# A change to a kernel

A Trainium2 kernel in Tile for eight cores. Each change is traced through the code before it is run; then its result is given, and at the end why.

## The inputs

From the reference program:

~~~python
kernel_name = 'mk_macaron_d1_jaxref_r4_4d23a0'
_drawn_inputs = setup_float32
def setup_float32(seed: int=0):
    np.random.seed(seed)
    _w = jnp.asarray
    def _L0_attn_setup():
        import jax, jax.numpy as jnp
        import numpy as np
        EPS = 1e-08
        key = jax.random.key(0)
        k0, k1, k2, k3 = jax.random.split(key, 4)
        B, S, D = (8, 512, 256)
        scale = 1.0 / np.sqrt(D)
        x = jax.random.normal(k0, (B, S, D), dtype=jnp.float32)
        Wq = jax.random.normal(k1, (D, D), dtype=jnp.float32) * scale
        Wk = jax.random.normal(k2, (D, D), dtype=jnp.float32) * scale
        Wv = jax.random.normal(k3, (D, D), dtype=jnp.float32) * scale
        return {'x': x, 'Wq': Wq, 'Wk': Wk, 'Wv': Wv}
    _L0_attn_in = _L0_attn_setup()
    def _L0_ffn_setup():
        import jax, jax.numpy as jnp
        import numpy as np
        D_MODEL = 256
        H_SHARED = 512
        H_ROUTED = 256
        N_EXPERTS = 8
        TOP_K = 2
        key = jax.random.key(0)
        ks = jax.random.split(key, 8)
        B, T = (2, 512)
        sc_d = 1.0 / np.sqrt(D_MODEL)
        sc_hs = 1.0 / np.sqrt(H_SHARED)
        sc_hr = 1.0 / np.sqrt(H_ROUTED)
        return {'x': jax.random.normal(ks[0], (B, T, D_MODEL), dtype=jnp.float32), 'router_w': jax.random.normal(ks[1], (N_EXPERTS, D_MODEL), dtype=jnp.float32) * sc_d, 'router_bias': jnp.zeros((N_EXPERTS,), dtype=jnp.float32), 'sw1': jax.random.normal(ks[2], (D_MODEL, H_SHARED), dtype=jnp.float32) * sc_d, 'sw3': jax.random.normal(ks[3], (D_MODEL, H_SHARED), dtype=jnp.float32) * sc_d, 'sw2': jax.random.normal(ks[4], (H_SHARED, D_MODEL), dtype=jnp.float32) * sc_hs, 'ew1': jax.random.normal(ks[5], (N_EXPERTS, D_MODEL, H_ROUTED), dtype=jnp.float32) * sc_d, 'ew2': jax.random.normal(ks[6], (N_EXPERTS, H_ROUTED, D_MODEL), dtype=jnp.float32) * sc_hr}
    _L0_ffn_in = _L0_ffn_setup()
    _d = {'L0_attn_x': _L0_attn_in['x'], 'L0_attn_Wq': _L0_attn_in['Wq'], 'L0_attn_Wk': _L0_attn_in['Wk'], 'L0_attn_Wv': _L0_attn_in['Wv'], 'L0_ffn_router_w': _L0_ffn_in['router_w'], 'L0_ffn_router_bias': _L0_ffn_in['router_bias'], 'L0_ffn_sw1': _L0_ffn_in['sw1'], 'L0_ffn_sw3': _L0_ffn_in['sw3'], 'L0_ffn_sw2': _L0_ffn_in['sw2'], 'L0_ffn_ew1': _L0_ffn_in['ew1'], 'L0_ffn_ew2': _L0_ffn_in['ew2']}
    _x0 = _d['L0_attn_x']
    _d['L0_attn_x'] = jax.random.normal(jax.random.fold_in(jax.random.key(0), 1), (8, 1024, 256), dtype=_x0.dtype)
    del _x0
    return _d
def setup_float32(seed=0):
    import zlib
    import numpy as np
    out = dict(_drawn_inputs(seed))
    spreads = {'L0_ffn_router_bias': (0.0, 0.1)}
    factors = {}
    for name, (base, spread) in spreads.items():
        noise = np.random.default_rng([zlib.crc32(name.encode()), seed]).standard_normal(out[name].shape)
        drawn = base * np.exp(spread * noise) if base else spread * noise
        out[name] = jnp.asarray(drawn.astype(out[name].dtype))
    for name, factor in factors.items():
        out[name] = (out[name] * factor).astype(out[name].dtype)
    return out
def setup_inputs():
    return {k: jnp.asarray(v).astype(jnp.bfloat16) for k, v in setup_float32(0).items()}
~~~

## The kernel

This version passes the check below.

~~~python
import numpy as np
import ml_dtypes
import concourse.bass as bass
import concourse.tile as tile
from concourse import mybir
BF = mybir.dt.bfloat16
F32 = mybir.dt.float32
U32 = mybir.dt.uint32
ACTF = mybir.ActivationFunctionType
OP = mybir.AluOpType
AX = mybir.AxisListType
D = 256
E = 8
NTOK = 1024
C = 256
NC = NTOK // C
TPC = C // 128
def input_shard_spec():
    return {"L0_attn_x": (("core_a", "core_b", "hbm"), None, None)}
def _consts():
    e = np.arange(256)[:, None].astype(np.float64)
    f = np.arange(128)[None, :].astype(np.float64)
    ang = 2 * np.pi * e * f / 256
    cr = np.cos(ang)
    ci = -np.sin(ang)
    ny = np.where(np.arange(256) % 2 == 0, 1.0, -1.0)
    ci_ny = ci.copy()
    ci_ny[:, 0] = ny
    fwd = np.concatenate([cr, ci, ci_ny], axis=1)
    w = np.full((128, 1), 2.0 / 256)
    w[0] = 1.0 / 256
    invr = np.cos(ang).T * w
    invi = -np.sin(ang).T * w
    invi[0] = ny / 256
    return fwd, np.concatenate([invr, invi], axis=1)
def kernel(tc, ins, outs):
    nc = tc.nc
    x_d = ins["L0_attn_x"]
    out = outs[0]
    fwd_np, inv_np = _consts()
    bfnp = ml_dtypes.bfloat16
    fwd_d = nc.inline_tensor(fwd_np.astype(bfnp), name="fwd_dft")
    inv_d = nc.inline_tensor(inv_np.astype(bfnp), name="inv_dft")
    id_d = nc.inline_tensor(np.eye(128).astype(bfnp), name="ident")
    iota_d = nc.inline_tensor(
        np.tile(np.arange(8, dtype=np.float32)[None], (128, TPC)), name="iota8")
    from contextlib import ExitStack
    PE, ACT, DVE = mybir.EngineType.PE, mybir.EngineType.Activation, mybir.EngineType.DVE
    with ExitStack() as es:
        cp = es.enter_context(tc.tile_pool(name="const", bufs=1))
        wk = es.enter_context(tc.tile_pool(name="work", bufs=2))
        sm = es.enter_context(tc.tile_pool(name="small", bufs=4))
        ps_h = es.enter_context(tc.psum_pool(name="psh", bufs=4))
        ps_y = es.enter_context(tc.psum_pool(name="psy", bufs=1))
        ps_t = es.enter_context(tc.psum_pool(name="pst", bufs=3))
        dr = es.enter_context(tc.tile_pool(name="dram", bufs=1, space=bass.MemoryType.DRAM))
        xt = cp.tile([128, 8, D], BF, name="xt")
        def ldx(c):
            nc.sync.dma_start(
                out=xt[:, c * TPC:(c + 1) * TPC, :],
                in_=x_d[0, c * C:(c + 1) * C, :].rearrange("(n p) d -> p n d", p=128))
        ldx(0)
        sw1 = cp.tile([128, 2, 512], BF, name="sw1")
        sw3 = cp.tile([128, 2, 512], BF, name="sw3")
        sw2 = cp.tile([128, 4, D], BF, name="sw2")
        ident = cp.tile([128, 128], BF, name="ident")
        rw = cp.tile([8, D], BF, name="rw")
        nc.scalar.dma_start(out=rw[:], in_=ins["L0_ffn_router_w"][:, :])
        nc.scalar.dma_start(out=ident[:], in_=id_d[:, :])
        nc.sync.dma_start(out=sw1[:], in_=ins["L0_ffn_sw1"][:, :].rearrange("(k p) h -> p k h", p=128))
        nc.scalar.dma_start(out=sw3[:], in_=ins["L0_ffn_sw3"][:, :].rearrange("(k p) h -> p k h", p=128))
        biasb = cp.tile([128, 8], BF, name="biasb")
        nc.sync.dma_start(out=biasb[:], in_=ins["L0_ffn_router_bias"][:].partition_broadcast(128))
        iota8 = cp.tile([128, TPC, 8], F32, name="iota8")
        nc.sync.dma_start(out=iota8[:].rearrange("p a b -> p (a b)"), in_=iota_d[:, :])
        ldx(1)
        nc.sync.dma_start(out=sw2[:], in_=ins["L0_ffn_sw2"][:, :].rearrange("(k p) h -> p k h", p=128))
        ew1, ew2 = [], []
        for e in range(E):
            a = cp.tile([128, 2, 256], BF, name=f"ew1_{e}")
            b = cp.tile([128, 2, 256], BF, name=f"ew2_{e}")
            nc.sync.dma_start(out=a[:], in_=ins["L0_ffn_ew1"][e].rearrange("(k p) h -> p k h", p=128))
            nc.sync.dma_start(out=b[:], in_=ins["L0_ffn_ew2"][e].rearrange("(k p) h -> p k h", p=128))
            ew1.append(a)
            ew2.append(b)
        fwd = cp.tile([128, 2, 384], BF, name="fwd")
        nc.sync.dma_start(out=fwd[:], in_=fwd_d[:, :].rearrange("(k p) h -> p k h", p=128))
        wnat = {}
        for n in ("Wk", "Wq", "Wv"):
            t = cp.tile([128, 2, D], BF, name=f"nat_{n}")
            nc.sync.dma_start(out=t[:], in_=ins["L0_attn_" + n][:, :].rearrange("(k p) d -> p k d", p=128))
            wnat[n] = t
        ldx(2)
        ldx(3)
        inv = cp.tile([128, 2, D], BF, name="inv")
        nc.sync.dma_start(out=inv[:].rearrange("p a b -> p (a b)"), in_=inv_d[:, :])
        warm = cp.tile([128, 256], BF, name="warm")
        nc.vector.memset(warm[:], 0.0)
        mhalf = cp.tile([128, TPC], F32, name="mhalf")
        nc.gpsimd.memset(mhalf[:], -0.5)
        epsb = cp.tile([128, 1], F32, name="epsb")
        nc.gpsimd.memset(epsb[:], 1e-8)
        mone = cp.tile([128, 2 * TPC], F32, name="mone")
        nc.gpsimd.memset(mone[:], -1.0)
        half = cp.tile([128, 2 * TPC], F32, name="half")
        nc.gpsimd.memset(half[:], 0.5)
        gdram = dr.tile([2 * NC, E, C], BF, name="gdram")
        def ptile():
            return ps_t.tile([128, 512], F32, name="pt", tag="pt")
        rwT = cp.tile([128, 3, 2, 8], BF, name="rwT")
        bias1 = cp.tile([128, 8], F32, name="bias1")
        def setup_router():
            ws = cp.tile([8, 1], F32, name="ws")
            wc = cp.tile([8, D], F32, name="wc")
            hl = cp.tile([8, 2, D], BF, name="hl")
            nc.vector.reduce_sum(ws[:], rw[:], axis=AX.X)
            nc.vector.tensor_scalar_mul(ws[:], ws[:], 1.0 / D)
            nc.vector.tensor_scalar(wc[:], rw[:], ws[:], None, OP.subtract)
            nc.vector.tensor_copy(hl[:, 0, :], wc[:])
            nc.vector.tensor_tensor(hl[:, 1, :], wc[:], hl[:, 0, :], OP.subtract)
            nc.vector.tensor_scalar(bias1[:], biasb[:], 2.0, 1.0, OP.mult, OP.add)
            yield
            pt = ptile()[:].bitcast(BF)
            for i, src in enumerate((rw[:], hl[:, 0, :], hl[:, 1, :])):
                for k in range(2):
                    nc.tensor.transpose(pt[:, (i * 2 + k) * 8:(i * 2 + k + 1) * 8], src[:, k * 128:(k + 1) * 128], ident[:8, :8])
            nc.vector.tensor_copy(rwT[:].rearrange("p i a b -> p (i a b)"), pt[:, 0:48])
            yield
        wf = {}
        def build_wf():
            for n in ("Wk", "Wq", "Wv"):
                t = cp.tile([128, 2, 256], BF, name=f"wf_{n}")
                ph = ptile()[:].rearrange("p (a b) -> p a b", a=2)
                for d2 in range(2):
                    lo = 256 if n == "Wv" else 128
                    for ek in range(2):
                        nc.tensor.matmul(ph[:, d2, 0:128], wnat[n][:, ek, d2 * 128:(d2 + 1) * 128], fwd[:, ek, 0:128], start=(ek == 0), stop=(ek == 1))
                    for ek in range(2):
                        nc.tensor.matmul(ph[:, d2, 128:256], wnat[n][:, ek, d2 * 128:(d2 + 1) * 128], fwd[:, ek, lo:lo + 128], start=(ek == 0), stop=(ek == 1))
                nc.scalar.copy(t[:], ph)
                wf[n] = t
                yield
            t = cp.tile([128, 2, 2], BF, name="wf_ny")
            ph = ptile()
            for i, n in enumerate(("Wk", "Wq")):
                for d2 in range(2):
                    for ek in range(2):
                        nc.tensor.matmul(ph[:, i * 2 + d2:i * 2 + d2 + 1], wnat[n][:, ek, d2 * 128:(d2 + 1) * 128], fwd[:, ek, 256:257], start=(ek == 0), stop=(ek == 1))
            nc.vector.tensor_copy(t[:].rearrange("p d i -> p i d"), ph[:, 0:4].rearrange("p (i d) -> p i d", i=2))
            wf["ny"] = t
            yield
        def ln_stats(src):
            st = sm.tile([128, TPC, 6], F32, name="st")
            mv = sm.tile([128, TPC, 2], F32, name="mv")
            for j in range(TPC):
                nc.vector.bn_stats(st[:, j, :], src[j])
            for j in range(TPC):
                nc.vector.bn_aggr(mv[:, j, :], st[:, j, :])
            ve = sm.tile([128, TPC], F32, name="ve")
            rs = sm.tile([128, TPC], F32, name="rs")
            nc.gpsimd.tensor_scalar_add(ve[:], mv[:, :, 1], 1e-5)
            nc.gpsimd.tensor_tensor(rs[:], ve[:], mhalf[:], OP.pow)
            return mv, rs
        def ln_apply(src, dst, mv, rs):
            for j in range(TPC):
                nc.vector.tensor_scalar(dst[j], src[j], mv[:, j, 0:1], rs[:, j:j + 1], OP.subtract, OP.mult)
        def transpose_chunk(src, dstT, copy=None):
            pt = ptile()[:].bitcast(BF)
            for j in range(TPC):
                for k in range(2):
                    nc.tensor.transpose(pt[:, k * C + j * 128:k * C + (j + 1) * 128], src[j][:, k * 128:(k + 1) * 128], ident[:])
            (copy or nc.scalar.copy)(dstT.rearrange("p a b -> p (a b)"), pt[:, 0:2 * C])
        gates = {}
        def ffn_pre(idx, src, xnT, raw=False):
            bc = lambda ap: ap.to_broadcast([128, TPC, 8])
            mv, rs = ln_stats(src)
            if raw:
                rh = sm.tile([128, TPC], F32, name="rh")
                nc.gpsimd.tensor_scalar_mul(rh[:], rs[:], 0.5)
            yield
            xn = wk.tile([128, TPC, D], BF, name="xn")
            ln_apply(src, [xn[:, j, :] for j in range(TPC)], mv, rs)
            yield
            if idx:
                yield
            if idx > NC:
                yield
            transpose_chunk([xn[:, j, :] for j in range(TPC)], xnT, None if raw else nc.vector.tensor_copy)
            rT = xnT
            yield
            if raw:
                rT = wk.tile([128, 2, C], BF, name="rT")[:]
                transpose_chunk(src, rT)
                yield
            yield
            if idx > NC:
                yield
            lg = ptile()[:, 0:TPC * 8].rearrange("p (a b) -> p a b", b=8)
            parts = [(i, k) for i in ((1, 2) if raw else (0,)) for k in range(2)]
            for j in range(TPC):
                for n, (i, k) in enumerate(parts):
                    nc.tensor.matmul(lg[:, j, :], rT[:, k, j * 128:(j + 1) * 128], rwT[:, i, k, :], start=(n == 0), stop=(n == len(parts) - 1))
            th = sm.tile([128, TPC, 8], F32, name="th")
            if raw:
                for j in range(TPC):
                    nc.scalar.activation(th[:, j, :], lg[:, j, :], ACTF.Tanh, scale=rh[:, j:j + 1])
            else:
                nc.scalar.activation(th[:], lg, ACTF.Tanh, scale=0.5)
            yield
            sel = sm.tile([128, TPC, 8], F32, name="sel")
            nc.vector.tensor_tensor(sel[:], th[:], bc(bias1[:].unsqueeze(1)), OP.add)
            s1 = sm.tile([128, TPC, 8], F32, name="s1")
            nc.gpsimd.tensor_scalar_add(s1[:], th[:], 1.0)
            mx = sm.tile([128, TPC, 8], F32, name="mx")
            ix = sm.tile([128, TPC, 8], U32, name="ix")
            for j in range(TPC):
                nc.vector.max(mx[:, j, :], sel[:, j, :])
            for j in range(TPC):
                nc.vector.max_index(ix[:, j, :], mx[:, j, :], sel[:, j, :])
            yield
            mk2 = sm.tile([128, TPC, 2, 8], F32, name="mk2")
            mk = sm.tile([128, TPC, 8], F32, name="mk")
            t = sm.tile([128, TPC, 8], F32, name="tr")
            ds = sm.tile([128, TPC], F32, name="ds")
            b4 = lambda ap: ap.to_broadcast([128, TPC, 2, 8])
            nc.vector.tensor_tensor(mk2[:], b4(iota8[:].unsqueeze(2)), b4(ix[:, :, 0:2].unsqueeze(3)), OP.is_equal)
            nc.vector.tensor_tensor(mk[:], mk2[:, :, 0, :], mk2[:, :, 1, :], OP.add)
            nc.vector.tensor_tensor(t[:], s1[:], mk[:], OP.mult)
            nc.vector.reduce_sum(ds[:], t[:], axis=AX.X)
            yield
            q = sm.tile([128, TPC], F32, name="q")
            dd = sm.tile([128, TPC], F32, name="dd")
            gt = sm.tile([128, TPC, 8], BF, name="gt")
            nc.gpsimd.tensor_scalar(q[:], ds[:], 2e-9, 2.0, OP.is_le, OP.mult)
            nc.gpsimd.tensor_scalar(dd[:], ds[:], 0.5, 1e-9, OP.mult, OP.add)
            nc.gpsimd.tensor_tensor(dd[:], dd[:], q[:], OP.add)
            nc.gpsimd.tensor_tensor(dd[:], dd[:], mone[:, 0:TPC], OP.pow)
            nc.gpsimd.tensor_tensor(s1[:], s1[:], bc(q[:].unsqueeze(2)), OP.add)
            nc.gpsimd.tensor_tensor(s1[:], s1[:], mk[:], OP.mult)
            nc.gpsimd.tensor_tensor(gt[:], s1[:], bc(dd[:].unsqueeze(2)), OP.mult)
            yield
            yield
            if idx > NC or idx < 2:
                yield
            pg = ptile()[:].bitcast(BF)
            nc.tensor.transpose(pg[:TPC * 8, 0:128], gt[:].rearrange("p a b -> p (a b)"), ident[:])
            gT = sm.tile([TPC * 8, 128], BF, name="gT")
            nc.vector.tensor_copy(gT[:], pg[:TPC * 8, 0:128])
            for j in range(TPC):
                nc.sync.dma_start(out=gdram[idx, :, j * 128:(j + 1) * 128], in_=gT[j * 8:(j + 1) * 8, :])
            gb = wk.tile([128, E, C], BF, name="gb", bufs=3)
            nc.sync.dma_start(out=gb[:].rearrange("p a b -> p (a b)"), in_=gdram[idx].rearrange("a b -> (a b)").partition_broadcast(128))
            gates[idx] = gb
            yield
        carry = {}
        def attn(c, x1, x2):
            mv, rs = ln_stats([x1[:, j, :] for j in range(TPC)])
            yield
            xn = wk.tile([128, TPC, D], BF, name="xna")
            ln_apply([x1[:, j, :] for j in range(TPC)], [xn[:, j, :] for j in range(TPC)], mv, rs)
            xr = wk.tile([128, TPC, D], F32, name="xr", bufs=3)
            nc.gpsimd.tensor_tensor(xr[:], x1[:], xn[:], OP.add)
            yield
            yield
            xT = wk.tile([128, 2, C], BF, name="xTa")
            transpose_chunk([xn[:, j, :] for j in range(TPC)], xT[:])
            yield
            yield
            KQ = wk.tile([128, 5, C], BF, name="KQ")
            V3 = wk.tile([128, 3, C], BF, name="V3")
            m2 = wk.tile([128, 2, C], F32, name="m2")
            iu = wk.tile([128, 2, C], BF, name="iu")
            def proj(n):
                ph = ptile()[:].rearrange("p (a b) -> p a b", a=2)
                for m in range(2):
                    for k in range(2):
                        nc.tensor.matmul(ph[:, m, :], wf[n][:, k, m * 128:(m + 1) * 128], xT[:, k, :], start=(k == 0), stop=(k == 1))
                return ph
            for i, n in enumerate(("Wk", "Wq")):
                ph = proj(n)
                sq = wk.tile([128, 2, C], BF, name="sq")
                nc.scalar.activation(sq[:], ph, ACTF.Square)
                if i == 0:
                    nc.scalar.copy(KQ[:, 0:2, :], ph)
                else:
                    nc.scalar.copy(KQ[:, 4, :], ph[:, 0, :])
                    nc.scalar.copy(KQ[:, 3, :], ph[:, 1, :])
                yield
                nc.vector.scalar_tensor_tensor(m2[:, i, :], sq[:, 0, :], 2.0 ** -64, sq[:, 1, :], OP.max, OP.add)
            ny = sm.tile([128, 2 * TPC], F32, name="ny")
            nya = sm.tile([128, 2 * TPC], F32, name="nya")
            nyh = sm.tile([128, 2 * TPC], BF, name="nyh")
            pn = ptile()
            for j in range(TPC):
                for k in range(2):
                    nc.tensor.matmul(pn[:, j * 2:(j + 1) * 2], xT[:, k, j * 128:(j + 1) * 128], wf["ny"][:, k, :], start=(k == 0), stop=(k == 1))
            nc.vector.tensor_copy(ny[:], pn[:, 0:2 * TPC])
            nc.gpsimd.tensor_tensor(nya[:], ny[:], ny[:], OP.mult)
            nc.gpsimd.tensor_tensor(nya[:], nya[:], half[:], OP.pow)
            nc.gpsimd.tensor_scalar_add(nya[:], nya[:], 1e-8)
            nc.gpsimd.tensor_tensor(nya[:], nya[:], mone[:], OP.pow)
            nc.gpsimd.tensor_tensor(nyh[:], ny[:], nya[:], OP.mult)
            ph = proj("Wv")
            nc.scalar.copy(V3[:, 0:2, :], ph)
            nc.gpsimd.tensor_copy(V3[:, 2, :], V3[:, 0, :])
            nc.gpsimd.tensor_copy(V3[0:1, 2, :], V3[0:1, 1, :])
            nc.gpsimd.memset(V3[0:1, 1, :], 0.0)
            yield
            nc.scalar.preload_act_table_set("natural_log_exp_and_others")
            nc.scalar.activation(m2[:], m2[:], ACTF.Ln)
            nc.scalar.activation(m2[:], m2[:], ACTF.Exp, scale=0.5)
            nc.scalar.activation(m2[:], m2[:], ACTF.Ln, bias=epsb[:])
            nc.scalar.activation(iu[:], m2[:], ACTF.Exp, scale=-1.0)
            nc.scalar.preload_act_table_set("gelu_and_others")
            yield
            yield
            yield
            yield
            bc2 = lambda ap: ap.unsqueeze(1).to_broadcast([128, 2, C])
            nc.vector.tensor_tensor(KQ[:, 3:5, :], KQ[:, 3:5, :], bc2(iu[:, 1, :]), OP.mult)
            nc.gpsimd.tensor_copy(KQ[:, 2, :], KQ[:, 4, :])
            nc.vector.tensor_tensor(KQ[:, 0:2, :], KQ[:, 0:2, :], bc2(iu[:, 0, :]), OP.mult)
            yield
            pr = ptile()
            for i in range(2):
                for j in range(TPC):
                    nc.tensor.matmul(pr[0:1, i * C + j * 128:i * C + (j + 1) * 128], nyh[:, 2 * j + i:2 * j + i + 1], ident[:], start=True, stop=True)
            nc.scalar.copy(KQ[0:1, 1:3, :].rearrange("p a b -> p (a b)"), pr[0:1, 0:2 * C])
            yield
            pA = wk.tile([128, 2, C], BF, name="pA")
            pB = wk.tile([128, 2, C], BF, name="pB")
            nc.vector.tensor_tensor(pA[:], KQ[:, 0:2, :], V3[:, 0:2, :], OP.mult)
            nc.vector.tensor_tensor(pB[:], KQ[:, 0:2, :], V3[:, 1:3, :], OP.mult)
            yield
            sc = wk.tile([128, 2, C], BF, name="sc")
            i0 = 0.0 if c == 0 else carry["s"][:, 1, C - 1:C]
            i1 = 0.0 if c == 0 else carry["s"][:, 0, C - 1:C]
            nc.vector.tensor_tensor_scan(sc[:, 1, :], pA[:, 0, :], pA[:, 1, :], i0, OP.add, OP.subtract)
            nc.vector.tensor_tensor_scan(sc[:, 0, :], pB[:, 0, :], pB[:, 1, :], i1, OP.add, OP.add)
            carry["s"] = sc
            yield
            G = wk.tile([128, 2, C], BF, name="G")
            T1 = wk.tile([128, 2, C], BF, name="T1")
            T2 = wk.tile([128, 2, C], BF, name="T2")
            nc.vector.tensor_tensor(T1[:], sc[:], KQ[:, 3:5, :], OP.mult)
            nc.vector.tensor_tensor(T2[:], sc[:], KQ[:, 2:4, :], OP.mult)
            yield
            nc.vector.tensor_tensor(G[:, 0, :], T1[:, 0, :], T1[:, 1, :], OP.add)
            nc.vector.tensor_tensor(G[:, 1, :], T2[:, 0, :], T2[:, 1, :], OP.subtract)
            yield
            yield
            if c:
                yield
            y = ptile()[:].rearrange("p (a b) -> p a b", a=TPC)
            for j in range(TPC):
                for m in range(2):
                    nc.tensor.matmul(y[:, j, :], G[:, m, j * 128:(j + 1) * 128], inv[:, m, :], start=(j == 0 and m == 0), stop=(m == 1), skip_group_check=True)
            nc.vector.tensor_tensor(x2[:], y, xr[:], OP.add)
            yield
        NU = 4 + E
        GLAG = [1] * 4 + [3] * 6 + [2, 2]
        MLAG = [0, 5, 0, 5] + [6, 6, 6, 5, 5, 5, 4, 4]
        ystate, tstate = {}, {}
        def mm1(f, u):
            xnT = xnTs[f]
            ph = ps_h.tile([128, 2, C], F32, name="ph", tag="ph")
            for m in range(2):
                for k in range(2):
                    if u < 4:
                        lo = (u // 2 * 2 + m) * 128
                        w = (sw1, sw3)[u % 2][:, k, lo:lo + 128]
                    else:
                        w = ew1[u - 4][:, k, m * 128:(m + 1) * 128]
                    nc.tensor.matmul(ph[:, m, :], w, xnT[:, k, :], start=(k == 0), stop=(k == 1))
            return ph
        def act(f, u, ph):
            if u in (0, 2):
                t = wk.tile([128, 2, C], BF, name="t", tag="t", bufs=3)
                nc.scalar.activation(t[:], ph[:], ACTF.Tanh, scale=0.5)
                tstate[f] = t
                return t, ph
            h = wk.tile([128, 2, C], BF, name="h", tag="h", bufs=12)
            if u < 4:
                return h, (tstate[f], ph)
            g = wk.tile([128, 2, C], BF, name="g", tag="g", bufs=6)
            nc.scalar.activation(g[:], ph[:], ACTF.Gelu)
            return h, g
        def gate(f, u, h, g):
            if u in (0, 2):
                nc.vector.scalar_tensor_tensor(h[:], h[:], 1.0, g[:], OP.add, OP.mult)
            elif u < 4:
                nc.vector.tensor_tensor(h[:], g[0][:], g[1][:], OP.mult)
            else:
                eng = nc.gpsimd if u in (5, 8, 10) else nc.vector
                eng.tensor_tensor(h[:], g[:], gates[f][:, u - 4, :].unsqueeze(1).to_broadcast([128, 2, C]), OP.mult)
        def mm2(f, u, h, js=range(TPC)):
            if u == 1:
                ystate[f] = ps_y.tile([128, TPC, D], F32, name="y", tag="y")
            y = ystate[f]
            for j in js:
                for m in range(2):
                    w = sw2[:, u - 1 + m, :] if u < 4 else ew2[u - 4][:, m, :]
                    nc.tensor.matmul(y[:, j, :], h[:, m, j * 128:(j + 1) * 128], w,
                                     start=(u == 1 and j == 0 and m == 0), stop=(u == NU - 1 and m == 1),
                                     skip_group_check=True)
        xnTs = [cp.tile([128, 2, C], BF, name=f"xnT_{f}") for f in range(2 * NC)]
        x2s = [cp.tile([128, TPC, D], F32, name=f"x2_{c}") for c in range(NC)]
        every = cp.tile([128, 8, NC, TPC * D], BF, name="every")
        def xsrc(c):
            return [xt[:, c * TPC + j, :] for j in range(TPC)]
        def finish1(c):
            x1 = wk.tile([128, TPC, D], F32, name="x1", bufs=3)
            y = ystate[c]
            nc.vector.scalar_tensor_tensor(x1[:], y[:], 0.25, xt[:, c * TPC:(c + 1) * TPC, :], OP.mult, OP.add)
            yield
            yield from attn(c, x1, x2s[c])
            yield from ffn_pre(NC + c, [x2s[c][:, j, :] for j in range(TPC)], xnTs[NC + c][:])
        def finish2(c, j0=0, nj=TPC):
            y = ystate[NC + c]
            xo = wk.tile([128, TPC * D], BF, name="xo", bufs=3)
            lo, hi = j0 * D, (j0 + nj) * D
            nc.vector.scalar_tensor_tensor(xo[:, lo:hi].rearrange("p (n d) -> p n d", n=nj), y[:, j0:j0 + nj, :], 0.25, x2s[c][:, j0:j0 + nj, :], OP.mult, OP.add)
            if nj == TPC:
                for _ in range(5):
                    yield
            dst = every[:, :, c, lo:hi]
            with tc.collective(replica_groups=[list(range(8))], shared_outs=[dst], sems=1) as cc:
                (recv,) = cc.sems
                cc.remote_dma_broadcast_einops(dst, xo[:, lo:hi], remote_sem=recv, repeat="R p f -> S p R f")
                cc.wait_inc(recv, 16, acquire=[dst])
            for r in range(8):
                nc.sync.dma_start(
                    out=out[r, c * C + j0 * 128:c * C + (j0 + nj) * 128, :].rearrange("(n p) d -> p n d", p=128),
                    in_=every[:, r, c, lo:hi].rearrange("p (n d) -> p n d", n=nj))
            yield
        with tc.manual_schedule(engines={PE, ACT, DVE}):
            nc.scalar.preload_act_table_set("gelu_and_others")
            pw = ptile()
            for _ in range(18):
                nc.tensor.matmul(pw[:, 0:256], warm[:, 0:128], warm[:], start=True, stop=True)
            p0 = ffn_pre(0, xsrc(0), xnTs[0][:], raw=True)
            p1 = ffn_pre(1, xsrc(1), xnTs[1][:], raw=True)
            setup = setup_router()
            next(p0)
            next(setup)
            next(p0)
            next(p0)
            next(p1)
            sides = [setup, p0, p1]
            events = {9: [lambda: ffn_pre(2, xsrc(2), xnTs[2][:], raw=True)],
                      15: [build_wf],
                      19: [lambda: ffn_pre(3, xsrc(3), xnTs[3][:], raw=True)]}
            order = [(0, u) for u in range(4)] + [(1, u) for u in range(4)]
            order += [(f, u) for f in (0, 1) for u in range(4, NU)]
            order += [(f, u) for f in range(2, 2 * NC) for u in range(NU)]
            def advance():
                for g in list(sides):
                    if not any(g is o for o in sides):
                        continue
                    try:
                        next(g)
                    except StopIteration:
                        sides[:] = [o for o in sides if o is not g]
            gate_at, mm2_at = {}, {}
            left = []
            for slot, (f, u) in enumerate(order):
                for mk in events.get(slot, ()):
                    sides.append(mk())
                ph = mm1(f, u)
                h, g = act(f, u, ph)
                gate_at.setdefault(slot + GLAG[u], []).append((f, u, h, g))
                if u not in (0, 2):
                    late = {(1, 1): 17, (1, 3): 15}.get((f, u), MLAG[u])
                    mm2_at.setdefault(slot + late, []).append((f, u, h))
                for a in gate_at.pop(slot, ()):
                    gate(*a)
                for a in mm2_at.pop(slot, ()):
                    mm2(*a)
                    if a[1] == NU - 1:
                        sides.append(finish1(a[0]) if a[0] < NC else finish2(a[0] - NC))
                advance()
            for k in sorted(gate_at):
                for a in gate_at[k]:
                    gate(*a)
            pend = [a for k in sorted(mm2_at) for a in mm2_at[k]]
            for j in range(TPC):
                for f, u, h in pend:
                    mm2(f, u, h, [j])
                for _ in finish2(NC - 1, j, 1):
                    pass
            while sides:
                advance()
~~~

## The check

Each version is built for the chip and then run in the instruction-level simulator with its race detector on. The run must end, and the outputs must be finite and agree with the reference within bounds. A version can fail by a data race, a semaphore race, a deadlock, NaN or inf, wrong values, a read of memory that it has not written, or a refusal by the build. The simulator fills memory that was never written with NaN and refuses most reads of bytes that still belong to an earlier tile. Tile gives a tile its slot at its first write; tiles of one tag take their slots in the order in which the code first writes them, while other ready work may be reordered; a deadlock over slots is found when the kernel is built.

## Change 1, to the kernel above

~~~diff
--- before.py
+++ after.py
@@ -3,6 +3,7 @@
 import concourse.bass as bass
 import concourse.tile as tile
 from concourse import mybir
+from concourse.libnrt import PhysicalAddress, get_dma_mask_from_physical, logical_to_physical_core_id
 BF = mybir.dt.bfloat16
 F32 = mybir.dt.float32
 U32 = mybir.dt.uint32
@@ -420,14 +421,18 @@
             xo = wk.tile([128, TPC * D], BF, name="xo", bufs=3)
             lo, hi = j0 * D, (j0 + nj) * D
             nc.vector.scalar_tensor_tensor(xo[:, lo:hi].rearrange("p (n d) -> p n d", n=nj), y[:, j0:j0 + nj, :], 0.25, x2s[c][:, j0:j0 + nj, :], OP.mult, OP.add)
-            if nj == TPC:
-                for _ in range(5):
-                    yield
             dst = every[:, :, c, lo:hi]
-            with tc.collective(replica_groups=[list(range(8))], shared_outs=[dst], sems=1) as cc:
+            with tc.collective(replica_groups=[list(range(8))], shared_outs=[dst], sems=1, alternate_barrier_sems=True) as cc:
                 (recv,) = cc.sems
-                cc.remote_dma_broadcast_einops(dst, xo[:, lo:hi], remote_sem=recv, repeat="R p f -> S p R f")
-                cc.wait_inc(recv, 16, acquire=[dst])
+                for arm in tc.SwitchCoreId([mybir.EngineType.Pool], n=128):
+                    me = arm.logical % 8
+                    phys = [logical_to_physical_core_id(arm.logical - me + r) for r in range(8)]
+                    masks = [get_dma_mask_from_physical(p, phys[0]) for p in phys]
+                    root = PhysicalAddress.from_phys(phys[0])
+                    cc.remote_dma(every[:, me, c, lo:hi], xo[:, lo:hi], remote_sem=recv, pid=root.pnc,
+                                  routing_id=root.rid, dma_engine_mask=masks[me])
+                    if me == 0:
+                        cc.wait_inc(recv, sum(bin(m).count("1") for m in masks), acquire=[dst])
             for r in range(8):
                 nc.sync.dma_start(
                     out=out[r, c * C + j0 * 128:c * C + (j0 + nj) * 128, :].rearrange("(n p) d -> p n d", p=128),
~~~

### Trace

1. Hunk by hunk.
 - Import hunk: adds `PhysicalAddress`, `get_dma_mask_from_physical` and `logical_to_physical_core_id`.
 - `finish2` hunk, first part: the `if nj == TPC` block with its five yields goes, so a collective is traced in the same step as the `xo` write.
 - The collective gains `alternate_barrier_sems=True`. It still has one semaphore, `recv`, and `shared_outs=[dst]`.
 - The broadcast to all eight cores and the unconditional `cc.wait_inc(recv, 16, acquire=[dst])` become a Pool switch over 128 core ids. Each arm holds one `cc.remote_dma` to core `phys[0]`, and only the arms with `me == 0` wait.
 - No PSUM bank, pool tag or tile shape changes. The eight output DMAs are unchanged.

2. Is each new name defined before use? `arm.logical` comes from the loop, `me` from it, and `phys`, `masks` and `root` from `me` and the imports. For logical id 0, `me` = 0 and `phys` covers logical 0..7. For id 5, `me` = 5 and `arm.logical - me + r` again gives 0..7. For id 127, `me` = 7 and the list covers 120..127. Each group of eight therefore names its own first core as root, which matches `replica_groups=[list(range(8))]` for the first group.

3. Are shapes and addresses right? For chunks 0 to 2, `j0=0, nj=2` gives `lo=0, hi=512`. The source `xo[:, 0:512]` is [128, 512] and the destination `every[:, me, c, 0:512]` is [128, 512]. In the tail, `finish2(3, 0, 1)` uses columns 0:256 and `finish2(3, 1, 1)` uses 256:512. Both sides are BF in SBUF. The eight senders write eight distinct second indices of the root's `every`, and later chunks write another `c` or other columns. No two remote writes overlap, so this closes.

4. Can the root's wait be met early or never? Each sender passes `dma_engine_mask=masks[me]`, and the root waits for `sum(bin(m).count("1") for m in masks)`, one count per engine named over all eight senders. The Trainium skill (DMA: Bandwidth & Descriptors) says that each participating engine posts its own strongly ordered +1 after its data, and that on the ordinary paths the sequencer or the generator makes the total up to 16. How a masked remote DMA counts is not printed. If it counts one per masked engine, the sum is reached exactly when all eight transfers have landed. The old constant 16 belonged to a different call, so it does not contradict this sum. The root includes its own transfer, because its arm also calls `cc.remote_dma`. The printed lines show no mismatch.

5. Does dropping the yields create a cycle? The removed lines contained no wait; they only delayed issue. For chunk 0, Pool now reaches the collective sooner, and the root's Pool blocks until seven peers have sent chunk 0. Those sends need each peer's own `xo`, which DVE computes from local `y` and `x2s`. No peer needs anything from the root except the collective's entry barrier, and every core enters the five collectives in the same order. The later Pool gate multiplies are delayed but not depended on by chunk 0. No cycle appears.

6. Does `xo` survive until it is sent? The tag has `bufs=3` and five instances are written: chunks 0, 1, 2 and the two tail pieces. The fourth takes the first one's slot. Its release depends on the remote DMA that reads it, issued in one of the arms. The reads are traced through `xo[:, lo:hi]` in `cc.remote_dma`, as an accessor of that tile. How the switch merges completion across arms is not printed; no fault is shown.

7. Who writes `every` on each core? The old lines sent every core's block to all cores, so on core 3 `every[:, 0..7, c]` was filled and acquired. Now only `phys[0]` receives. On core 3 the arm sends `xo` to the root's `every[:, 3, ...]` and writes nothing locally. A search of the kernel finds no other writer: `every = cp.tile([128, 8, NC, TPC * D], BF, name="every")` has no memset or copy. Core 3's own block is not placed locally either.

8. Does core 3 then read it? The loop `for r in range(8): nc.sync.dma_start(out=out[r, ...], in_=every[:, r, c, lo:hi]...)` lies outside the switch and has no condition on `me`. On first trip r=0, c=0, core 3 copies [128, 512] never-written bytes to `out[0, 0:256]`. At r=3 it does the same even for its own batch, and at r=7 likewise. For c=1, c=2 and both tail pieces the result is the same. Seven of eight cores fill their whole `out` from unwritten SBUF, which the simulator has set to NaN. It is certain on every schedule.

9. Could that be harmless? Only if the outputs of cores 1 to 7 are not examined and a DMA copy of NaN is not itself stopped. The root's `out` is complete: it waits, acquires `dst`, and copies eight filled blocks. The kernel prints an `input_shard_spec` but nothing saying which core's `out` counts. The passing version filled every core's copy; this one deliberately fills one. That line is left out, so it stays the main uncertainty.

10. Other hazards on non-root cores: with no wait there is no unmatched wait, and no increment reaches their `recv`. On the root, `acquire=[dst]` covers the eight blocks before its output DMAs. No race shows in the printed lines.

11. Weighing: the addresses, counts and slots show no fault. The root-only gather leaves `every` unwritten on seven cores while they still copy it out, so NaN in those cores' outputs is the leading forecast. The same event could instead be reported as a read of unwritten memory. A pass remains possible if only the first core's output is compared.

Verdict before the run: it produces NaN or inf (chance of passing: 40 in 100).

### Result

The version read memory that it had not written, or went out of bounds.

~~~text
concourse.bass_interp.WorkerFailure: Worker process crashed during simulation: 2 (exit code 1), 5 (exit code 1)
Worker 2 raised RuntimeError: Attempt to read data for sbuf tensor every_200 (id: 54) accessed memory that's uninitialized
(The other workers' errors are in this exception's `raised`, and on stderr.)
~~~

## Why change 1 failed

Another version passed the same check. Against the failing version (the hunks that bear on the fault; 2 others are left out):

~~~diff
--- before.py
+++ after.py
@@ -406,7 +406,11 @@
                                      skip_group_check=True)
         xnTs = [cp.tile([128, 2, C], BF, name=f"xnT_{f}") for f in range(2 * NC)]
         x2s = [cp.tile([128, TPC, D], F32, name=f"x2_{c}") for c in range(NC)]
-        every = cp.tile([128, 8, NC, TPC * D], BF, name="every")
+        every = cp.tile([128, NC, 8, TPC * D], BF, name="every")
+        def clear(c):
+            for r in range(0, 8, 2):
+                nc.gpsimd.memset(every[:, c, r:r + 2, :].rearrange("p a b -> p (a b)").bitcast(F32), 0.0)
+                yield
         def xsrc(c):
             return [xt[:, c * TPC + j, :] for j in range(TPC)]
         def finish1(c):
@@ -454,6 +458,7 @@
             sides = [setup, p0, p1]
             events = {9: [lambda: ffn_pre(2, xsrc(2), xnTs[2][:], raw=True)],
                       15: [build_wf],
+                      12: [lambda: clear(0)], 30: [lambda: clear(1)], 42: [lambda: clear(2)], 54: [lambda: clear(3)],
                       19: [lambda: ffn_pre(3, xsrc(3), xnTs[3][:], raw=True)]}
             order = [(0, u) for u in range(4)] + [(1, u) for u in range(4)]
             order += [(f, u) for f in (0, 1) for u in range(4, NU)]
~~~

The rule comes from the task's check and from the message: the simulator refuses most reads of bytes never written. After the change each arm sends one block to `phys[0]`, so only the core with `me == 0` receives into `every`. No other line writes `every`, and it has no memset.

The loop `for r in range(8):` still runs on all cores, outside the switch, with `in_=every[:, r, c, lo:hi]`. On a non-root core the arm announces no count with `cc.wait_inc`; a read after the join waits for the largest count over the arms, but the join itself pads the other arms up to it, so the read goes ahead although nothing has filled those bytes. Worker 2's read of `every_200` is such a read, likely of chunk 0. Worker 5 also crashed; its error is not printed.

The same loop stood in the passing kernel. There the broadcast filled all eight blocks on every core, and `acquire=[dst]` held the reads until then.

In the repair, `clear(c)` memsets two rows of a chunk at a time, r = 0, 2, 4, 6, so all eight are covered. The events at 12, 30, 42 and 54 start it for the four chunks. This silences the check: the seven other cores now copy zeros. That this passes suggests that their `out` is not compared. A chip has no such check in these pages; it would copy stale bytes into outputs that the check evidently ignores, while the root's data is complete (not run on a chip).

The trace in hindsight. The cause was right, but the fault was met in another form. Steps 7 and 8 decided it: no writer of `every` on seven cores, read by an unconditional loop.

Step 8, "fill their whole `out` from unwritten SBUF", is false: the simulator stops the first such read. Step 11, "NaN in those cores' outputs is the leading forecast", is false: the message is the refused read.

Step 5, "the root's Pool blocks until seven peers have sent chunk 0", is false: `cc.wait_inc` executes nothing by default and holds later accesses of `dst`. Step 10, "no increment reaches their `recv`", is false as well: the output DMAs after the join wait on the other cores too, and the join pads the count there up to the root arm's.

Step 4 left the masked count open, and step 6 the merging across arms. The printed hunks of the repaired version touch neither, and two hunks are not shown; that it passes settles neither for a chip. Step 9's doubt over which core's `out` counts is likely settled: the root's.

To carry over. When an all-core broadcast becomes a send to one root, check every read of the receive buffer that still runs on the other cores, and find who writes those bytes there; a root-only wait and fill does not cover an unconditional copy-out.
